# A change to a kernel

A Trainium2 kernel in raw Bass. Each change is traced through the code before it is run; then its result is given, and at the end why.

## The inputs

The reference program's inputs, by name, type and shape:

~~~text
L0_attn_hidden_states: float32 [8, 512, 128]
L0_attn_Wq: float32 [128, 128]
L0_attn_Wk: float32 [128, 128]
L0_attn_Wv: float32 [128, 128]
L0_attn_Wlr: float32 [32, 128]
L0_attn_Wg: float32 [128, 128]
L0_attn_Wo: float32 [128, 128]
L0_attn_cq: float32 [128, 4]
L0_attn_ck: float32 [128, 4]
L0_attn_cv: float32 [128, 4]
L0_attn_W_in_init: float32 [1, 4, 16, 8]
L0_attn_W_out_init: float32 [1, 4, 16, 8]
L0_attn_ln_g: float32 [8]
L0_attn_ln_b: float32 [8]
L0_ffn_W_router: float32 [8, 128]
L0_ffn_W_gate: float32 [8, 512, 128]
L0_ffn_W_up: float32 [8, 512, 128]
L0_ffn_W_down: float32 [8, 128, 512]
L1_attn_in_proj_w: float32 [128, 512]
L1_attn_conv_w: float32 [256, 1, 4]
L1_attn_conv_b: float32 [256]
L1_attn_x_proj_w: float32 [256, 96]
L1_attn_dt_proj_w: float32 [64, 256]
L1_attn_dt_proj_b: float32 [256]
L1_attn_A_log: float32 [256, 16]
L1_attn_D_param: float32 [256]
L1_attn_out_proj_w: float32 [256, 128]
L1_ffn_gate_w: float32 [128, 8]
L1_ffn_gate_b: float32 [8]
L1_ffn_w1: float32 [8, 128, 512]
L1_ffn_b1: float32 [8, 512]
L1_ffn_w2: float32 [8, 512, 128]
L1_ffn_b2: float32 [8, 128]
~~~

## The kernel

This version passes the check below. Parts that the changes do not touch are left out, as marked.

~~~python
from contextlib import ExitStack
import concourse.bass as bass
from concourse import mybir
F32 = mybir.dt.float32
BF16 = mybir.dt.bfloat16
I32 = mybir.dt.int32
U32 = mybir.dt.uint32
ALU = mybir.AluOpType
ACT = mybir.ActivationFunctionType
AX_X = mybir.AxisListType.X
P = 128
B, L, D = 8, 512, 128
T = B * L
NT = T // P
G4 = NT // 4
H, HD, DI, CH = 16, 8, 4, 16
NCH = L // CH
E = 8
F = 512
FC = F // P
CONV = 4
TILES_A = 2 * T // P + E
CAP = int(1.25 * T / E)
CT = CAP // P
DIN, NS, DTR = 256, 16, 64
XD = DTR + 2 * NS
GD = DIN // P
TPS = 3
ROUTED_STEPS = TILES_A // TPS
FIRST = 3
AFTER = FIRST + ROUTED_STEPS
SPLIT = 3 * P
PARTS = ((0, SPLIT), (SPLIT, L))
EPS = 1e-5
SKIP = 1 << 20
def bc(ap, axis, n):
    a = ap.unsqueeze(axis)
    shape = list(a.shape)
    shape[axis] = n
    return a.broadcast_to(shape)
def flat(a):
    return a if len(a.shape) == 2 else a.rearrange("p a b -> p (a b)") if len(a.shape) == 3 else a.rearrange("p a b c -> p (a b c)")
class Region:
    def __init__(self, tile):
        self.cols, self.at = flat(tile), 0
    def take(self, *shape):
        n = 1
        for s in shape:
            n *= s
        a = self.cols[:, self.at:self.at + n]
        self.at += n
        assert self.at <= self.cols.shape[1]
        if len(shape) == 2:
            a = a.rearrange("p (a b) -> p a b", a=shape[0])
        if len(shape) == 3:
            a = a.rearrange("p (a b c) -> p a b c", a=shape[0], b=shape[1])
        return a
class Order:
    def __init__(self, eng, sem):
        self.eng, self.sem, self.base, self.n = eng, sem, 0, 0
    def mark(self, ins):
        self.n += 1
        ins.then_inc(self.sem, 1)
        return self.n
    def wait(self, n=None):
        n = self.n if n is None else n
        v = self.base + n
        self.eng.wait_ge(self.sem, v)
    def link(self, ins):
        self.mark(ins)
        self.wait()
    def loop(self, c, first, per):
        self.base, self.n = c * per + first, 0
    def end(self, first, per, trips):
        assert self.n == per, (self.n, per)
        self.base, self.n = first + per * trips, 0
    def total(self):
        return self.base + self.n
def build(nc, d):
    with ExitStack() as ctx:
        def sb(name, shape, dt=F32):
            return ctx.enter_context(nc.sbuf_tensor(name, shape, dt))
        def sem(name):
            return ctx.enter_context(nc.semaphore(name))
        def dram(name, shape):
            return nc.dram_tensor(name, shape, F32).ap()
        qkv_scr = dram("qkv_scr", [3, P, T])
        lr_scr = dram("lr_scr", [2 * H, T])
        o_scr = [dram(f"o_scr{n}", [B * H, HD * (hi - lo)]) for n, (lo, hi) in enumerate(PARTS)]
        slots_x = dram("slots_x", [TILES_A * P, D])
        slots_y = dram("slots_y", [TILES_A * P, D])
        slots_x1 = dram("slots_x1", [E * CAP, D])
        slots_y1 = dram("slots_y1", [E * CAP, D])
        bc_scr = dram("bc_scr", [2 * 2 * NS, L])
        ps = ctx.enter_context(nc.psum_tensor("ps", [P, 8, 512], F32))
        ident = sb("ident", [P, P])
        upper = sb("upper", [P, P])
        ones = sb("ones", [P, P])
        iota_e = sb("iota_e", [P, E])
        iota_t = sb("iota_t", [P, TILES_A])
        first_of_e = sb("first_of_e", [P, E, NT])
        x = sb("x", [P, NT, D])
        xn = sb("xn", [P, NT, D])
        xnT = sb("xnT", [P, T])
        stats = sb("stats", [P, NT, 6])
        mv = sb("mv", [P, NT, 2])
        rstd = sb("rstd", [P, NT])
        wproj = sb("wproj", [P, 4 * P])
        wlr = sb("wlr", [P, 2 * H])
        wo = sb("wo", [P, D])
        taps = sb("taps", [P, 3, CONV])
        ln_gb = sb("ln_gb", [P, 2])
        wrt = sb("wrt", [P, E])
        wg_a = sb("wg_a", [P, E * F])
        wu_a = sb("wu_a", [P, E * F])
        wd_a = sb("wd_a", [P, E * FC * D])
        cv = sb("cv", [P, 4, L])
        gateT = sb("gateT", [P, T])
        K = sb("K", [P, HD, L])
        V = sb("V", [P, HD, L])
        Q = sb("Q", [P, HD, L])
        O = sb("O", [P, HD, L])
        nrm = sb("nrm", [P, 2, L])
        LR = sb("LR", [P, 2, L])
# ... lines 125 to 139 left out
            def __init__(self, tile):
                r = Region(tile)
                self.lg, self.mask, self.rank, self.keep = (r.take(NT, E) for _ in range(4))
                self.oh, self.prod = (r.take(2, NT, E) for _ in range(2))
                self.tot, self.inc = (r.take(E, NT) for _ in range(2))
                self.rest = r
# ... lines 146 to 149 left out
        TMP = xnT[:].rearrange("p (e t) -> p e t", e=HD)
# ... lines 151 to 158 left out
        LZ = r.take(2, L)
        PP = r.take(2 * DI, CH, HD)
        PQ = r.take(HD, DI, CH)
        SC, CS = r.take(DI * HD, CH + 1), r.take(DI * HD, CH + 1)
        EK, EQ = r.take(DI, CH), r.take(DI, CH)
        VV = r.take(2, HD * CH)
        r = Region(LZ)
        OP = r.take(DI, HD, CH)
# ... lines 167 to 173 left out
        def group_tiles(g):
            k, half = groups[g]
            return [4 * b + k for b in range(4 * half, 4 * half + 4)]
        def by_group(a, g):
            k, half = groups[g]
            return a.rearrange("p (b k) c -> p k b c", k=4)[:, k, 4 * half:4 * half + 4, :]
        def oT_of(g):
            k, half = groups[g]
            n, at = (0, k * P) if k < 3 else (1, 0)
            return oT[n][:, 4 * half:4 * half + 4, at:at + P], gate_bt[:, 4 * half:4 * half + 4, k * P:(k + 1) * P]
        X = sb("X", [P, 2 * DI * HD])
        r = Region(wproj[:])
        KK, VC = r.take(2 * CH, HD), r.take(CH, HD)
        WI, WO = sb("WI", [P, 2, DI * HD]), sb("WO", [P, 2, DI * HD])
        MK, MQ, ZK, ZQ = (sb(n, [P, CH]) for n in ("MK", "MQ", "ZK", "ZQ"))
        M2, M3, Z2, Z3 = (sb(n, [P, 2 * DI]) for n in ("M2", "M3", "Z2", "Z3"))
        GR = sb("GR", [P, 4, DI * HD])
# ... lines 191 to 217 left out
        def c_rows(c):
            return c_later if c else c_first
        yT1 = xgT1
        y1_first = K[:].rearrange("p e t -> p (e t)").rearrange("p (i c) -> p i c", c=D)
        def dA(k):
            return (dA_near, dA_far)[k // 4 % 2][:, k % 4, :]
# ... lines 224 to 349 left out
        PIECES = 14
        NCU = 3 * B
        ZEROED = 16 * (TILES_A // 4 + E * CAP // (4 * P))
        def since(eng, s, v):
            if not (isinstance(v, int) and v <= 0):
                eng.wait_ge(s, v)
        LAST = B - 1
        LAST_ORDER = (0, 1, 4, 5, 6, 2, 3, 7)
        def own(c):
            return c in (0, LAST)
        def product(c, g, n):
            if n < 0:
                c, n = c - 1, n + NS
            if own(c):
                return (own_g0, own_g1)[g], (NS if c else 0) + n + 1
            return (yc_ready, yc_g1_ready)[g], (c - 1) * NS + n + 1
        UNITS = NS // 2 + 1
        def units(c):
            return NS if own(c) else UNITS
        def units_before(c):
            return NS + (c - 1) * UNITS if c else 0
        def unit_ready(c, u):
            if own(c):
                return product(c, 1, u)
            if u < UNITS - 2:
                return y_paired, (c - 1) * (UNITS - 2) + u + 1
            return product(c, 1, u + NS - UNITS)
        def piece_units(c, n):
            if own(c):
                return ()
            twice = (2, 11, 13) if c <= 4 else (11, 13)
            q = (c - 1) * 19 - max(c - 5, 0) + n + sum(m < n for m in twice)
            return (q, q + 1) if n in twice else (q,)
        def in_bank(r, g):
            return (6, 7, 7, 6)[g] if r == 0 else 7 if (r, g) == (1, 1) else 6
        def delta_bank(r, g):
            return 6 if r else 7 - g
        def pq_of(eng, c):
            return eng.tensor_tensor(PQ, bc(Q[:, :, bass.ds(c * CH, CH)], 2, DI),
                                     bc(WI[:, 1, :].rearrange("p (D e) -> p e D", D=DI), 3, CH), ALU.mult)
        def op_of(eng):
            return eng.tensor_tensor(OP, bc(EQ, 2, HD), CS.rearrange("p (D e) l -> p D e l", D=DI)[:, :, :, 1:CH + 1], ALU.mult)
        block = ctx.enter_context(nc.Block())
        @block.sync
        def _(sp):
# ... lines 395 to 403 left out
            def heads_load(b):
                for w, dst in ((1, K), (2, V), (0, Q)):
                    cu = 3 * b + w
                    sp.wait_ge(stored[cu % 4], 16 * (cu // 4 + 1))
                    sp.dma_start(dst[b * H:(b + 1) * H, :, :],
                                 qkv_scr[w].rearrange("(h e) (b t) -> b h e t", h=H, b=B)[b]).then_inc(heads_loaded, 16)
                sp.wait_ge(lr_stored[b % 2], 16 * (b // 2 + 1))
                sp.dma_start(LZ[b * H:(b + 1) * H, :, :],
                             lr_scr.rearrange("(h j) (b t) -> b h j t", h=H, b=B)[b]).then_inc(heads_loaded, 16)
# ... lines 413 to 448 left out
            def turn(n):
                lo, hi = PARTS[n]
                sp.wait_ge(o_ready, n + 1)
                sp.dma_start(o_scr[n].rearrange("p (e t) -> p e t", e=HD), O[:, :, lo:hi]).then_inc(o_stored, 16)
                sp.wait_ge(o_stored, 16 * (n + 1))
                sp.dma_start(oT[n], o_scr[n].rearrange("(b h) (e t) -> (h e) b t", h=H, e=HD)).then_inc(oT_loaded, 16)
            turn(0)
            sp.wait_ge(o_ps, NCH + 1)
            for g in range(4):
                sp.dma_start(x[:, 8 * g:8 * g + 8, :],
                             d["x"].rearrange("(i p) c -> p i c", p=P)[:, 8 * g:8 * g + 8, :]).then_inc(x_loaded, 16)
            turn(1)
            def expert_loads(e, k):
                sp.dma_start(w_e1[k], d["w_e1"][bass.ds(e * P, P), :]).then_inc(e1_loaded[k], 16)
                sp.dma_start(flat(w_e2[k]), d["w_e2"][:, bass.ds(e * FC * D, FC * D)]).then_inc(e1_loaded[k], 16)
                sp.dma_start(xg1[k], slots_x1[bass.ds(e * CAP, CAP), :].rearrange("(i p) c -> p i c", p=P)).then_inc(e1_loaded[k], 16)
            def expert_store(e):
                sp.wait_ge(moe_out, e * PIECES + PIECES)
                sp.dma_start(slots_y1[bass.ds(e * CAP, CAP), :].rearrange("(i p) c -> p i c", p=P), yg1).then_inc(y1_stored, 16)
            def bc_store(r):
                sp.wait_ge(xd_copied, r + 1)
                sp.dma_start(bc_scr[2 * NS * (r % 2):2 * NS * (r % 2 + 1), :], xd1[DTR:XD, :]).then_inc(bc_stored, 16)
            def b_load(c, q):
                if q == 0:
                    sp.wait_ge(bc_stored, 16 * (c + 1))
                since(sp, b_used, c * NS + 2 * q - 2)
                pair = bc_scr.rearrange("(q n) t -> q (n t)", n=2)
                at = NS * (c % 2) + q
                sp.dma_start(b_rows[:, 2 * (q % 2):2 * (q % 2) + 2, :].rearrange("p n t -> p (n t)"),
                             pair[at:at + 1, :].partition_broadcast(P).rearrange("p o t -> p (o t)")).then_inc(b_loaded[q % 2], 16)
            def c_load(c, q):
                if q == 0:
                    sp.wait_ge(bc_stored, 16 * (c + 1))
                if 4 * c + q >= 2:
                    sp.wait_ge(*product(c, 1, 4 * q - 5))
                four = bc_scr.rearrange("(q n) t -> q (n t)", n=4)
                at = NS // 2 * (c % 2) + NS // 4 + q
                sp.dma_start(c_rows(c)[:, 4 * (q % 2):4 * (q % 2) + 4, :].rearrange("p n t -> p (n t)"),
                             four[at:at + 1, :].partition_broadcast(P).rearrange("p o t -> p (o t)")).then_inc(c_loaded[q % 2], 16)
# ... lines 488 to 524 left out
        def _(pool):
# ... lines 526 to 550 left out
            def scatter(lo, hi):
                for i in range(lo, hi):
                    for j in range(2):
                        pool.indirect_dma_start(out=slots_x, out_offset=bass.IndirectOffsetOnAxis(ap=sl_put[:, j, i:i + 1], axis=0),
                                                in_=xn[:, i, :], in_offset=None).then_inc(scattered, 16)
            tiles_before = NT // 2 - 2
            scatter(0, tiles_before)
            for c in range(FIRST):
                pool.wait_ge(rec_k, c + 1)
                scatter(tiles_before + (NT - tiles_before) * c // FIRST, tiles_before + (NT - tiles_before) * (c + 1) // FIRST)
            def q_product(c):
                pool.wait_ge(p3_ready, c)
                pool.wait_ge(q_ps, c)
                pq_of(pool, c).then_inc(pq_ready, 1)
            def o_product(c):
                pool.wait_ge(qh_ready, c + 1)
                pool.wait_ge(o_ps, c + 1)
                op_of(pool).then_inc(op_ready, 1)
            q_product(FIRST)
            with pool.Fori(FIRST, AFTER - 1) as c:
                o_product(c)
                q_product(c + 1)
            o_product(AFTER - 1)
            q_product(AFTER)
            def gather(lo, hi):
                for i in range(lo, hi):
                    for j, dst in enumerate((xn[:], xnT[:].rearrange("p (i c) -> p i c", c=D))):
                        pool.indirect_dma_start(out=dst[:, i, :], out_offset=None, in_=slots_y,
                                                in_offset=bass.IndirectOffsetOnAxis(ap=sl_put[:, j, i:i + 1], axis=0)
                                                ).then_inc(y_gathered[i // 4], 16)
            for k in range(TPS):
                pool.wait_ge(y_stored[k], 16 * (ROUTED_STEPS + 1))
            beside = 5
            for c in range(AFTER, NCH - 1):
                gather(beside * (c - AFTER), beside * (c - AFTER) + 2)
                o_product(c)
                q_product(c + 1)
                gather(beside * (c - AFTER) + 2, beside * (c + 1 - AFTER))
            gather(beside * (NCH - 1 - AFTER), NT)
            for g in range(G4):
                pool.wait_ge(y_gathered[g], 16 * 8)
            pool.wait_ge(slots_ready, 2)
            pool.wait_ge(xn_ready, 2 * NT)
            for i in range(NT):
                for j in range(2):
                    pool.indirect_dma_start(out=slots_x1, out_offset=bass.IndirectOffsetOnAxis(ap=sl_put[:, j, i:i + 1], axis=0),
                                            in_=xn[:, i, :], in_offset=None, bounds_check=E * CAP - 1,
                                            oob_is_err=False).then_inc(scattered1, 16)
            def delta_sum(r, s, g):
                pool.wait_ge(sp_log, r * GD + (g + 1))
                pool.tensor_tensor(del1[s][:, g, :], del1[s][:, g, :], sp1[:, g, :], ALU.add).then_inc(delta_ready, 1)
            def delta_h(r, s, g):
                pool.wait_ge(delta_ready, r * GD + (g + 1))
                pool.tensor_tensor(dh1[s][:, g, :], del1[s][:, g, :], h1[s][:, g, :], ALU.mult).then_inc(dh_made, 1)
# ... lines 605 to 648 left out
        def _(pe):
            pe.wait_ge(consts_ready, 6)
            def logits(layer, tiles, w):
                for i in tiles:
                    m = pe.matmul(ps[:, logit_bank[layer], i * E:(i + 1) * E], xnT[:, i * P:(i + 1) * P], w, start=True, stop=True)
                return m
            def ranks(layer):
                pe.wait_ge(mask_ready, layer + 1)
                mk = route[layer].mask.rearrange("p i e -> p (i e)")
                pe.matmul(ps[:, rank_bank[layer], 0:NT * E], upper[:], mk, start=True, stop=True).then_inc(ranks_ps, 1)
                pe.matmul(ps[:, logit_bank[layer], 0:NT * E], ones[:], mk, start=True, stop=True).then_inc(ranks_ps, 1)
# ... lines 660 to 686 left out
            def xg_T(c, k):
                pe.wait_ge(xg_loaded[k], c * 16 - (FIRST - 1) * 16)
                since(pe, y_copied, c * TPS - FIRST * TPS + (k - 2))
                pe.transpose(ps[:, 0, 0:P], xg[:, k, :], ident[:]).then_inc(xg_used, 1)
            def up(c, k):
                n0 = c * TPS - FIRST * TPS
                off = pe.value_load(texp_i[0:1, bass.ds(n0 + k, 1)], min_val=0, max_val=(E - 1) * F)
                pe.wait_ge(xgT_copied, n0 + (k + 1))
                pe.matmul(ps[:, 1 + 2 * k, :], xgT[:, k, :], wg_a[:, bass.ds(off, F)], start=True, stop=True).then_inc(gu_ps, 1)
                pe.matmul(ps[:, 2 + 2 * k, :], xgT[:, k, :], wu_a[:, bass.ds(off, F)], start=True, stop=True).then_inc(gu_ps, 1)
            def hid_T(c, k):
                pe.wait_ge(hid_ready, c * TPS - FIRST * TPS + (k + 1))
                for f in range(FC):
                    t = pe.transpose(ps[:, 1 + 2 * k, f * P:(f + 1) * P], hid[:, k, f * P:(f + 1) * P], ident[:])
                t.then_inc(hidT_ps, 1)
            def down(c, k):
                n0 = c * TPS - FIRST * TPS
                off = pe.value_load(texp_i[0:1, bass.ds(n0 + k, 1)], min_val=0, max_val=(E - 1) * F)
                pe.wait_ge(hidT_copied, n0 + (k + 1))
                pe.wait_ge(y_copied, n0 + (k + 1))
                for f in range(FC):
                    m = pe.matmul(ps[:, 0, 0:D], hidT[:, k, f * P:(f + 1) * P],
                                  wd_a[:, bass.ds(off + f * D, D)], start=(f == 0), stop=(f == FC - 1))
                m.then_inc(y_ps, 1)
            def q_sums(c, lo, hi):
                if lo == 0:
                    pe.wait_ge(pq_ready, c + 1)
                    pe.wait_ge(o_copied, c + 1)
                for e in range(lo, hi):
                    m = pe.matmul(ps[:, 7, 0:DI * CH], ident[:], PQ[:, e, :, :], start=(e == 0), stop=(e == HD - 1))
                if hi == HD:
                    m.then_inc(q_ps, 1)
            def o_sums(c):
                pe.wait_ge(op_ready, c + 2)
                for r in range(DI):
                    m = pe.matmul(ps[:, 7, 0:HD * CH], ident[:], OP[:, r, :, :], start=(r == 0), stop=(r == DI - 1))
                m.then_inc(o_ps, 1)
            def step(c, here, before=False, after=False):
                if here:
                    xg_T(c, 2)
                if before:
                    hid_T(c - 1, 2)
                q_sums(c, 0, 4)
                if before:
                    down(c - 1, 2)
                if here:
                    up(c, 2)
                q_sums(c, 4, HD)
                for k in range(2):
                    if after:
                        xg_T(c + 1, k)
                    if here:
                        hid_T(c, k)
                        down(c, k)
                    if after:
                        up(c + 1, k)
                    if k == 0:
                        o_sums(c)
            with pe.Fori(0, FIRST - 1) as c:
                step(c, False)
            step(FIRST - 1, False, after=True)
            step(FIRST, True, after=True)
            with pe.Fori(FIRST + 1, AFTER - 1) as c:
                step(c, True, before=True, after=True)
            step(AFTER - 1, True, before=True)
            def over_e(a, bank, n):
                for e in range(HD):
                    m = pe.matmul(ps[:, bank, 0:n], ident[:], a[:, e, :], start=(e == 0), stop=(e == HD - 1))
                return m
            def o_mean(n, bank):
                lo, hi = PARTS[n]
                pe.wait_ge(o_copied, hi // CH + 1)
                over_e(O[:, :, lo:hi], bank, hi - lo).then_inc(o_mean_ps, 1)
            def o_variance(n, bank):
                lo, hi = PARTS[n]
                pe.wait_ge(o_squared, n + 1)
                over_e(o_sq[:, :, 0:hi - lo], bank, hi - lo).then_inc(o_var_ps, 1)
            def attention_out(g):
                pe.wait_ge(oT_ready, g + 1)
                a = oT_of(g)[0]
                for j in range(4):
                    m = pe.matmul(ps[:, group_bank[g], j * P:(j + 1) * P], a[:, j, :], wo[:], start=True, stop=True)
                m.then_inc(s_ps, 1)
            def turn(g):
                pe.wait_ge(xn_ready, NT + 4 * g + 4)
                pe.wait_ge(s_used, g + 1)
                for j, i in enumerate(group_tiles(g)):
                    t = pe.transpose(ps[:, group_bank[g], j * P:(j + 1) * P], xn[:, i, :], ident[:])
                t.then_inc(xnT_ps, 1)
            def route_group(g):
                pe.wait_ge(xnT_copied, G4 + g + 1)
                m = logits(1, group_tiles(g), w_rt1)
                if g == G4 - 1:
                    m.then_inc(logits_ps, 1)
            o_mean(0, 1)
            step(AFTER, False, before=True)
            o_variance(0, 2)
            for c in range(AFTER + 1, NCH - 1):
                step(c, False)
            for g in range(6):
                attention_out(g)
            step(NCH - 1, False)
            o_mean(1, 0)
            o_variance(1, 7)
            pe.wait_ge(w1_loaded, 16 * N_W1)
            for g in range(G4):
                turn(g)
                if g >= 1:
                    route_group(g - 1)
                if g == 3:
                    attention_out(6)
                    attention_out(7)
            route_group(G4 - 1)
            def piece(q):
                e, p = divmod(q, PIECES)
                k = e % 2
                if p == 0:
                    pe.wait_ge(e1_loaded[k], 48 * (e // 2 + 1))
                since(pe, moe_out, q)
                bank = ps[:, 7, :]
                if p < 2:
                    for i in range(4 * p, min(4 * p + 4, CT)):
                        m = pe.transpose(bank[:, (i % 4) * P:(i % 4 + 1) * P], xg1[k][:, i, :], ident[:])
                elif p < 10:
                    f, half = divmod(p - 2, 2)
                    m = pe.matmul(bank[:, 0:CAP // 2], w_e1[k][:, f * P:(f + 1) * P],
                                  xgT1[:, half * (CAP // 2):(half + 1) * (CAP // 2)], start=True, stop=True)
                elif p < 12:
                    half = p - 10
                    for f in range(FC):
                        m = pe.matmul(bank[:, 0:CAP // 2], w_e2[k][:, f, :],
                                      hid1[:, f, half * (CAP // 2):(half + 1) * (CAP // 2)], start=(f == 0), stop=(f == FC - 1))
                else:
                    for i in range(4 * (p - 12), min(4 * (p - 12) + 4, CT)):
                        m = pe.transpose(bank[:, (i % 4) * D:(i % 4 + 1) * D], yT1[:, i * P:(i + 1) * P], ident[:])
                m.then_inc(moe_ps, 1)
            def inner(r, g):
                bank = ps[:, in_bank(r, g), :]
                if g < GD:
                    for sh in range(CONV):
                        m = pe.matmul(bank[:, sh:L], w_cv[:, CONV - 1 - sh, g * P:(g + 1) * P], xnT[:, r * L:(r + 1) * L - sh],
                                      start=(sh == 0), stop=(sh == CONV - 1))
                else:
                    m = pe.matmul(bank, w_inp[:, g * P:(g + 1) * P], xnT[:, r * L:(r + 1) * L], start=True, stop=True)
                m.then_inc(inp_ps, 1)
            def low_rank(r, s):
                pe.wait_ge(h1_ready, r * GD + GD)
                for g in range(GD):
                    m = pe.matmul(ps[0:XD, 6, :], w_x1[:, g, :], h1[s][:, g, :], start=(g == 0), stop=(g == GD - 1))
                m.then_inc(xd_ps, 1)
            def delta(r, g):
                pe.matmul(ps[:, delta_bank(r, g), :], w_dt1[0:DTR, g * P:(g + 1) * P], xd1[0:DTR, :], start=True, stop=True).then_inc(dl_ps, 1)
            def sum_g0(c, n):
                if n == 0:
                    since(pe, s1_copied, c)
                pe.wait_ge(*product(c, 0, n))
                pe.matmul(ps[:, 4, :], ident[:], yc_g0[:, n % 4, :], start=(n == 0), stop=(n == NS - 1)).then_inc(y0_used, 1)
            def sum_g1(c, u):
                pe.wait_ge(*unit_ready(c, u))
                pe.matmul(ps[:, 5, :], ident[:], yo_g1[(units_before(c) + u) % 3], start=(u == 0), stop=(u == units(c) - 1)).then_inc(y1_used, 1)
            def skip(c, s, g):
                if c == 0 and g == 0:
                    pe.wait_ge(diag_ready, GD)
                pe.matmul(ps[:, 4 + g, :], d_diag[g], h1[s][:, g, :], start=False, stop=False)
            def last_sums(c, n):
                if own(c):
                    sum_g1(c, NS - 2 + n)
                else:
                    for u in ((UNITS - 3, UNITS - 2), (UNITS - 1,))[n]:
                        sum_g1(c, u)
                sum_g0(c, NS - 2 + n)
            def out_proj(c, s):
                pe.wait_ge(yt_ready, c * GD + GD)
                for j in range(4):
                    for g in range(GD):
                        m = pe.matmul(ps[:, 4, j * D:(j + 1) * D], res1[s][:, g, j * P:(j + 1) * P], w_o1[:, g, :], start=(g == 0), stop=(g == GD - 1))
                m.then_inc(s1_ps, 1)
            def row(c, s):
                t = 1 - s
                r, r2 = c + 1, c + 2
                each = {4: (0, 1), 5: (2, 3), **{n: (n - 2,) for n in range(6, NS)}}
                pairs = {n: (n // 2 - 2,) for n in range(4, NS, 2)}
                for n in range(NS):
                    now = piece_units(c, n)
                    if n < 2 and c:
                        last_sums(c - 1, n)
                    if n == 3 and c:
                        out_proj(c - 1, t)
                    for m in each.get(n, ()):
                        sum_g0(c, m)
                    if now:
                        piece(now[0])
                    for u in (each if own(c) else pairs).get(n, ()):
# ... lines 880 to 928 left out
        def _(act):
# ... lines 930 to 939 left out
            def silu(cu):
                act.wait_ge(conv_done, cu + 1)
                act.activation(cv[:, cu % 4, :], cv[:, cu % 4, :], ACT.Silu).then_inc(silu_done, 1)
# ... lines 943 to 976 left out
            def xT(c, k):
                act.wait_ge(xg_used, c * TPS - (FIRST * TPS - k - 1))
                act.activation(xgT[:, k, :], ps[:, 0, 0:P], ACT.Copy).then_inc(xgT_copied, 1)
            def silu_gate(c, k):
                act.wait_ge(gu_ps, c * (2 * TPS) - (FIRST * 2 * TPS - 2 * k - 1))
                act.activation(th[:, k, :], ps[:, 1 + 2 * k, :], ACT.Silu).then_inc(gate_silu, 1)
            def hT(c, k):
                act.wait_ge(hidT_ps, c * TPS - (FIRST * TPS - k - 1))
                act.activation(hidT[:, k, :], ps[:, 1 + 2 * k, :], ACT.Copy).then_inc(hidT_copied, 1)
            def y(c, k):
                act.wait_ge(y_ps, c * TPS - (FIRST * TPS - k - 1))
                act.wait_ge(y_stored[k], c * 16 - (FIRST - 1) * 16)
                act.activation(yg[:, k, :], ps[:, 0, 0:D], ACT.Copy).then_inc(y_copied, 1)
            def o_copy(c):
                act.wait_ge(o_ps, c + 2)
                act.activation(O[:, :, bass.ds(c * CH, CH)], ps[:, 7, 0:HD * CH].rearrange("p (d l) -> p d l", d=HD), ACT.Copy).then_inc(o_copied, 1)
            def packed(a, c, n):
                return a[:, :, bass.ds(c * CH, n * CH)].rearrange("p e t -> p t e")
            def step(c, here, before=False, after=False, start=False, last=False, early=None, late=None):
                def exp(t, ready, done, scale=1.0):
                    act.wait_ge(ready, c + 1)
                    act.activation(t, t, ACT.Exp, scale=scale).then_inc(done, 1)
                if start:
                    exp(E3[:, DI:2 * DI, :], rec_3, exp_3, temper)
                else:
                    exp(E3, rec_3, exp_3, temper)
                exp(EK, rec_k, exp_k)
                if not start:
                    o_copy(c - 1)
                if before:
                    y(c - 1, 1)
                if here:
                    xT(c, 2)
                if before:
                    hT(c - 1, 2)
                if not last:
                    act.activation(VC, packed(V, c, 1), ACT.Copy).then_inc(v_packed, 1)
                    act.activation(KK, packed(K, c, 2), ACT.Copy).then_inc(k_packed, 1)
                if before:
                    y(c - 1, 2)
                if here:
                    act.preload_act_table(ACT.Silu)
                    for k in range(TPS):
                        silu_gate(c, k)
                    act.preload_act_table(ACT.Exp)
                if early:
                    early()
                if not last:
                    exp(E2, rec_2, exp_2, temper)
                if after:
                    xT(c + 1, 0)
                exp(EQ, rec_q, exp_q)
                if here:
                    hT(c, 0)
                if not last:
                    act.activation(VV.rearrange("p j (e l) -> p e j l", e=HD),
                                   V[:, :, bass.ds(c * CH, 2 * CH)].rearrange("p e (j l) -> p e j l", j=2), ACT.Copy).then_inc(v_pair, 1)
                if here:
                    y(c, 0)
                if after:
                    xT(c + 1, 1)
                if here:
                    hT(c, 1)
                if late:
                    late()
            step(0, False, start=True)
            with act.Fori(1, FIRST - 1) as c:
                step(c, False)
            step(FIRST - 1, False, after=True)
            step(FIRST, True, after=True)
            with act.Fori(FIRST + 1, AFTER - 1) as c:
                step(c, True, before=True, after=True)
            step(AFTER - 1, True, before=True)
            def o_square(n):
                lo, hi = PARTS[n]
                act.wait_ge(o_centred, n + 1)
                act.activation(o_sq[:, :, 0:hi - lo], O[:, :, lo:hi], ACT.Square).then_inc(o_squared, 1)
            def o_deviation(n):
                lo, hi = PARTS[n]
                act.wait_ge(o_var, n + 1)
                act.activation(nrm[:, 0, lo:hi], nrm[:, 0, lo:hi], ACT.Sqrt).then_inc(o_root, 1)
            def first_deviation():
                act.preload_act_table(ACT.Sqrt)
                o_deviation(0)
                act.preload_act_table(ACT.Exp)
            def oT_scale(gs):
                for g in gs:
                    act.wait_ge(oT_loaded, 16 * (g // 6 + 1))
                    a = oT_of(g)[0]
                    act.activation(a, a, ACT.Identity, scale=ln_gb[:, 0:1], bias=ln_gb[:, 1:2]).then_inc(oT_scaled, 1)
            def decay_rates():
                act.wait_ge(w1_loaded, 16 * N_W1)
                o.link(act.activation(a_neg, a_neg, ACT.Exp))
                o.link(act.activation(a_neg, a_neg, ACT.Copy, scale=-1.0))
            step(AFTER, False, before=True, late=lambda: o_square(0))
            step(AFTER + 1, False, early=first_deviation)
            step(AFTER + 2, False, early=decay_rates, late=lambda: oT_scale(range(6)))
            step(AFTER + 3, False)
            step(NCH - 1, False, last=True)
            o_copy(NCH - 1)
            def mix_silus(gs):
                for g in gs:
                    act.wait_ge(mix_ready, g + 1)
                    v = xn[:, 4 * g:4 * g + 4, :]
                    act.activation(v, v, ACT.Silu).then_inc(mix_silu, 1)
            def ln_root(g):
                act.wait_ge(ln_var, g + 2)
                v = by_group(rstd[:].unsqueeze(2), g)
                act.activation(v, v, ACT.Sqrt).then_inc(ln_std, 1)
            def xnT_copy(g):
                k, half = groups[g]
                act.wait_ge(xnT_ps, G4 + g + 1)
                act.activation(xnT[:].rearrange("p (b k t) -> p k b t", b=B, k=4)[:, k, 4 * half:4 * half + 4, :],
                               ps[:, group_bank[g], :].rearrange("p (b t) -> p b t", b=4), ACT.Copy).then_inc(xnT_copied, 1)
            act.preload_act_table(ACT.Silu)
            mix_silus(range(4))
            o_square(1)
            mix_silus(range(4, G4))
            act.preload_act_table(ACT.Sqrt)
            o_deviation(1)
            ln_root(0)
            ln_root(1)
            xnT_copy(0)
            ln_root(2)
            xnT_copy(1)
            ln_root(3)
            xnT_copy(2)
            ln_root(4)
            oT_scale((6, 7))
            xnT_copy(3)
            ln_root(5)
            xnT_copy(4)
            xnT_copy(5)
            ln_root(6)
            ln_root(7)
            xnT_copy(6)
            xnT_copy(7)
            act.wait_ge(logits_ready, 2)
            act.activation(route[1].lg, route[1].lg, ACT.Exp).then_inc(probs_ready, 1)
            def piece(q):
                e, p = divmod(q, PIECES)
                act.wait_ge(moe_ps, q + 1)
                bank = ps[:, 7, :]
                if p < 2:
                    w = min(4, CT - 4 * p) * P
                    i = act.activation(xgT1[:, 4 * p * P:4 * p * P + w], bank[:, 0:w], ACT.Copy)
                elif p < 10:
                    f, half = divmod(p - 2, 2)
                    i = act.activation(hid1[:, f, half * (CAP // 2):(half + 1) * (CAP // 2)], bank[:, 0:CAP // 2], ACT.Relu,
                                       bias=b_e1[:, e, f:f + 1])
                elif p < 12:
                    half = p - 10
                    i = act.activation(yT1[:, half * (CAP // 2):(half + 1) * (CAP // 2)], bank[:, 0:CAP // 2], ACT.Identity,
                                       bias=b_e2[:, e:e + 1])
                else:
                    w = min(4, CT - 4 * (p - 12))
                    if p == 12:
                        act.wait_ge(y1_stored, 16 * (e + 1))
                    i = act.activation(yg1[:, 4 * (p - 12):4 * (p - 12) + w, :], bank[:, 0:w * D].rearrange("p (i c) -> p i c", c=D), ACT.Copy)
                i.then_inc(moe_out, 1)
            def taps1(r, s, g):
                act.wait_ge(inp_ps, r * (2 * GD) + (g + 1))
                act.activation(h1[s][:, g, :], ps[:, in_bank(r, g), :], ACT.Identity, bias=conv_b1[:, g:g + 1]).then_inc(conv1_done, 1)
            def silu_res(r, s, g):
                act.wait_ge(inp_ps, r * (2 * GD) + (GD + g + 1))
                act.activation(res1[s][:, g, :], ps[:, in_bank(r, GD + g), :], ACT.Silu).then_inc(res_ready, 1)
            def silus(r, s):
                silu_res(r, s, 0)
                for g in range(GD):
                    act.wait_ge(conv1_done, r * GD + (g + 1))
                    act.activation(h1[s][:, g, :], h1[s][:, g, :], ACT.Silu).then_inc(h1_ready, 1)
                silu_res(r, s, 1)
            def xd_copy(r, s):
                act.wait_ge(xd_ps, r + 1)
                since(act, bc_stored, 16 * r)
                act.activation(xd1[0:XD, :], ps[0:XD, 6, :], ACT.Copy).then_inc(xd_copied, 1)
            def softplus_parts(r, s, g):
                act.wait_ge(dl_ps, r * GD + (g + 1))
                act.activation(sp1[:, g, :], ps[:, delta_bank(r, g), :], ACT.Abs, bias=dt_b1[:, g:g + 1]).then_inc(sp_abs, 1)
                act.activation(del1[s][:, g, :], ps[:, delta_bank(r, g), :], ACT.Relu, bias=dt_b1[:, g:g + 1]).then_inc(sp_ready, 1)
            def softplus_exp(r, s):
                for g in range(GD):
                    act.wait_ge(sp_abs, r * GD + (g + 1))
                    act.activation(sp1[:, g, :], sp1[:, g, :], ACT.Exp, scale=-1.0).then_inc(sp_exp, 1)
            def softplus_log(r, s):
                for g in range(GD):
                    act.wait_ge(sp_exp, r * GD + (g + 1))
                    act.activation(sp1[:, g, :], sp1[:, g, :], ACT.Ln, bias=1.0).then_inc(sp_log, 1)
            def decays(c, s, n):
                if n == 0:
                    act.wait_ge(delta_ready, c * GD + GD)
                for g in range(GD):
                    k = GD * n + g
                    since(act, scanned, c * (GD * NS) + (k - 7))
                    act.activation(dA(k), del1[s][:, g, :], ACT.Exp, scale=a_neg[:, g, n:n + 1]).then_inc(dA_ready, 1)
# ... lines 1172 to 1199 left out
            def dh_copy(r, s, g):
                act.wait_ge(dh_made, r * GD + (g + 1))
                since(act, (inject0, b_used)[g], r * NS)
                act.activation(ps[:, 2 + g, :], dh1[s][:, g, :], ACT.Copy).then_inc(dh_ready, 1)
            def s1_copy(c):
                act.wait_ge(s1_ps, c + 1)
                act.activation(s1[:, bass.ds(c * L, L)], ps[:, 4, :], ACT.Copy).then_inc(s1_copied, 1)
# ... lines 1207 to 1222 left out
            def scale(g):
                act.wait_ge(y1_gathered[g], 16 * 8)
                for j, dst in enumerate((y1_first, xnT[:].rearrange("p (i c) -> p i c", c=D))):
                    for i in range(4 * g, 4 * g + 4):
                        a = act.activation(dst[:, i, :], dst[:, i, :], ACT.Copy, scale=w12[:, j, i:i + 1])
                a.then_inc(y1_scaled, 1)
# ... lines 1229 to 1238 left out
        def _(dve):
            o = Order(dve, dve_order)
            tt = dve.tensor_tensor
            def layernorm():
                for i in range(NT):
                    o.mark(dve.bn_stats(stats[:, i, :], x[:, i, :]))
                o.wait()
                for i in range(NT):
                    o.mark(dve.bn_aggr(mv[:, i, :], stats[:, i, :]))
                o.wait()
                dve.tensor_scalar_add(rstd[:], mv[:, :, 1], EPS).then_inc(ln_var, 1)
                dve.wait_ge(ln_std, 1)
                o.link(dve.reciprocal(rstd[:], rstd[:]))
                for i in range(NT):
                    dve.tensor_scalar(xn[:, i, :], x[:, i, :], mv[:, i, 0:1], rstd[:, i:i + 1], ALU.subtract, ALU.mult).then_inc(xn_ready, 1)
# ... lines 1254 to 1352 left out
            def rows(a):
                return bc(a.rearrange("p d l -> p l d"), 1, DI)
            def fast(a):
                return bc(a.rearrange("p (D d) -> p D d", D=DI), 2, CH)
            def by_row(a, e):
                return bc(e, 2, HD), bc(a, 1, DI)
            def keys_of(c):
                return K[:, :, bass.ds(c * CH, CH)]
            red = dve.tensor_reduce
            over_D = lambda a: a.rearrange("p D l -> p l D")
            state = lambda a: a.rearrange("p (D e) -> p D e", D=DI)
            both = lambda a: a.rearrange("p j (D e) -> p (j D) e", D=DI)
            SK = S3[:, DI:2 * DI, :]
            steps_of = lambda a: a.rearrange("p (D e) l -> p D e l", D=DI)
            o.mark(dve.tensor_copy(WI[:, 1, :], X[:, 0:DI * HD]))
            o.wait()
# ... lines 1369 to 1375 left out
            tt(E3[:, DI:2 * DI, :], SK, bc(M3[:, DI:2 * DI], 2, CH), ALU.subtract).then_inc(rec_3, 1)
            def step(c, routed, first=False, last=False, alone=False, early=None, late=None):
                ts = bass.ds(c * CH, CH)
                kc, vc = K[:, :, ts], V[:, :, ts]
                lr_of = lambda j, c: LR[:, j, bass.ds(c * CH, 1)]
                n0 = c * TPS - FIRST * TPS
                def gated(k):
                    if not routed:
                        return
                    dve.wait_ge(gate_silu, n0 + (k + 1))
                    dve.wait_ge(gu_ps, n0 * 2 + (2 * k + 2))
                    tt(hid[:, k, :], th[:, k, :], ps[:, 2 + 2 * k, :], ALU.mult).then_inc(hid_ready, 1)
# ... lines 1388 to 1424 left out
                def q_softmax():
                    dve.wait_ge(q_ps, c + 1)
                    m_q = o.mark(red(MQ[:], ps[:, 7, 0:DI * CH].rearrange("p (D l) -> p l D", D=DI), AX_X, ALU.max))
                    o.wait(m_q)
                    tt(EQ, ps[:, 7, 0:DI * CH].rearrange("p (D l) -> p D l", D=DI), bc(MQ[:], 1, DI), ALU.subtract).then_inc(rec_q, 1)
                def q_sum():
                    dve.wait_ge(exp_q, c + 1)
                    z_q = o.mark(red(ZQ[:], over_D(EQ), AX_X, ALU.add))
                    o.wait(z_q)
                    return o.mark(dve.reciprocal(ZQ[:], ZQ[:]))
                def q_apply(r_q):
                    o.wait(r_q)
                    tt(EQ, EQ, bc(ZQ[:], 1, DI), ALU.mult).then_inc(qh_ready, 1)
                def o_product():
                    dve.wait_ge(qh_ready, c + 1)
                    dve.wait_ge(o_ps, c + 1)
                    op_of(dve).then_inc(op_ready, 1)
                if last:
                    q_softmax()
                    q_apply(q_sum())
                    o_product()
                    return
                o.wait(run)
                o.mark(dve.tensor_copy(WO[:, 0, :], CS[:, :, CH]))
                w_o = o.mark(dve.scalar_tensor_tensor(WO[:, 1, :], GR[:, 3], lr_of(1, c), CS[:, :, CH], ALU.mult, ALU.add))
                dve.wait_ge(v_packed, c + 1)
                o.wait(w_o)
                p_2 = o.mark(tt(PP, bc(VC, 1, 2 * DI), bc(both(WO[:]), 2, CH), ALU.mult))
                o.wait(p_2)
                s_2 = o.mark(red(S2, PP, AX_X, ALU.add))
                o.wait(s_2)
                m_2 = o.mark(red(M2[:], S2, AX_X, ALU.max))
                o.wait(m_2)
                tt(E2, S2, bc(M2[:], 2, CH), ALU.subtract).then_inc(rec_2, 1)
                q_softmax()
                gated(0)
                if late:
                    late()
                dve.wait_ge(exp_2, c + 1)
                z_2 = o.mark(red(Z2[:], E2, AX_X, ALU.add))
                g_2 = o.mark(tt(G2, bc(kc, 1, 2 * DI), bc(E2, 2, HD), ALU.mult))
                o.wait(z_2)
                r_2 = o.mark(dve.reciprocal(Z2[:], Z2[:]))
                q_apply(q_sum())
                o.wait(g_2)
                s_2 = o.mark(red(both(GR[:, 0:2]), G2, AX_X, ALU.add))
                if alone:
                    o_product()
                else:
                    gated(1)
                o.wait(s_2)
                n_2 = o.mark(tt(both(GR[:, 0:2]), both(GR[:, 0:2]), bc(Z2[:], 2, HD), ALU.mult))
                o.wait(n_2)
                w_1 = o.mark(dve.scalar_tensor_tensor(WI[:, 0, :], GR[:, 0], lr_of(0, c), WI[:, 1, :], ALU.mult, ALU.add))
                dve.wait_ge(pq_ready, c + 1)
                o.wait(w_1)
                w_2 = o.mark(dve.scalar_tensor_tensor(WI[:, 1, :], GR[:, 1], lr_of(0, c), WI[:, 0, :], ALU.mult, ALU.add))
                dve.wait_ge(k_packed, c + 1)
                o.wait(w_2)
                k2 = KK.rearrange("p (j l) e -> p j (l e)", j=2)
                tt(PP, bc(k2, 2, DI), bc(both(WI[:]), 2, CH), ALU.mult).then_inc(p3_ready, 1)
                dve.wait_ge(p3_ready, c + 1)
                s_3 = o.mark(red(S3, PP, AX_X, ALU.add))
                o.wait(s_3)
                m_3 = o.mark(red(M3[:], S3, AX_X, ALU.max))
                m_k = o.mark(red(MK[:], over_D(SK), AX_X, ALU.max))
                o.wait(m_k)
                tt(EK, SK, bc(MK[:], 1, DI), ALU.subtract).then_inc(rec_k, 1)
                tt(E3, S3, bc(M3[:], 2, CH), ALU.subtract).then_inc(rec_3, 1)
                gated(2)
            PER_R = PER_P = 30
            step(0, False, first=True, alone=True)
            for lo, hi, routed in ((1, FIRST, False), (FIRST, AFTER, True)):
                first, per = o.total(), PER_R if routed else PER_P
                with dve.Fori(lo, hi) as c:
                    o.loop(c, first - lo * per, per)
                    step(c, routed, alone=not routed)
                o.end(first, per, hi - lo)
            def o_centre(n):
                lo, hi = PARTS[n]
                dve.wait_ge(o_mean_ps, n + 1)
                dve.scalar_tensor_tensor(O[:, :, lo:hi], bc(ps[:, (1, 0)[n], 0:hi - lo], 1, HD), -1.0 / HD, O[:, :, lo:hi],
                                         ALU.mult, ALU.add).then_inc(o_centred, 1)
            def o_var_of(n):
                lo, hi = PARTS[n]
                dve.wait_ge(o_var_ps, n + 1)
                dve.tensor_scalar(nrm[:, 0, lo:hi], ps[:, (2, 7)[n], 0:hi - lo], 1.0 / HD, EPS, ALU.mult, ALU.add).then_inc(o_var, 1)
            def o_scale(n):
                lo, hi = PARTS[n]
                dve.wait_ge(o_root, n + 1)
                o.link(dve.reciprocal(nrm[:, 0, lo:hi], nrm[:, 0, lo:hi]))
                tt(O[:, :, lo:hi], O[:, :, lo:hi], bc(nrm[:, 0, lo:hi], 1, HD), ALU.mult).then_inc(o_ready, 1)
            def gates(gs):
                for g in gs:
                    dve.wait_ge(oT_scaled, g + 1)
                    a, gate = oT_of(g)
                    tt(a, a, gate, ALU.mult).then_inc(oT_ready, 1)
            step(AFTER, False, late=lambda: o_centre(0))
            step(AFTER + 1, False, early=lambda: o_var_of(0), late=lambda: o_scale(0))
            step(AFTER + 2, False)
            step(AFTER + 3, False, late=lambda: gates(range(6)))
            step(NCH - 1, False, last=True)
            o.wait()
            def combine(g):
                a, b2 = xn[:, 4 * g:4 * g + 4, :], xnT[:].rearrange("p (i c) -> p i c", c=D)[:, 4 * g:4 * g + 4, :]
                dve.wait_ge(y_gathered[g], 16 * 8)
                o.mark(tt(a, a, bc(w12[:, 0, 4 * g:4 * g + 4], 2, D), ALU.mult))
                o.link(tt(b2, b2, bc(w12[:, 1, 4 * g:4 * g + 4], 2, D), ALU.mult))
                tt(a, a, b2, ALU.add).then_inc(mix_ready, 1)
            def add_group(g):
                v, xs = by_group(xn[:], g), by_group(x[:], g)
                dve.wait_ge(s_ps, g + 1)
                dve.wait_ge(mix_silu, G4)
                tt(v, v, ps[:, group_bank[g], :].rearrange("p (b c) -> p b c", b=4), ALU.mult).then_inc(s_used, 1)
                dve.wait_ge(s_used, g + 1)
                return o.mark(tt(xs, xs, v, ALU.add))
            def group_stats(g, added):
                o.wait(added)
                for i in group_tiles(g):
                    o.mark(dve.bn_stats(stats[:, i, :], x[:, i, :]))
                o.wait()
                for i in group_tiles(g):
                    o.mark(dve.bn_aggr(mv[:, i, :], stats[:, i, :]))
                o.wait()
                dve.tensor_scalar_add(by_group(rstd[:].unsqueeze(2), g), by_group(mv[:], g)[:, :, 1:2], EPS).then_inc(ln_var, 1)
            def group_norm(g):
                dve.wait_ge(ln_std, g + 2)
                v = by_group(rstd[:].unsqueeze(2), g)
                o.link(dve.reciprocal(v, v))
                for i in group_tiles(g):
                    dve.tensor_scalar(xn[:, i, :], x[:, i, :], mv[:, i, 0:1], rstd[:, i:i + 1], ALU.subtract, ALU.mult).then_inc(xn_ready, 1)
            dve.wait_ge(w1_loaded, 16 * N_W1)
            tt(w_cv, cw_rows, bc(w_inp[:, 0:DIN], 1, CONV), ALU.mult).then_inc(w_cv_ready, 1)
            for g in range(3):
                combine(g)
            o_centre(1)
            for g in range(3, G4):
                combine(g)
            o_var_of(1)
            dve.wait_ge(x_loaded, 128)
            a0 = add_group(0)
            a1 = add_group(1)
            o_scale(1)
            group_stats(0, a0)
            group_stats(1, a1)
            group_norm(0)
            a = add_group(2)
            group_norm(1)
            group_stats(2, a)
            a = add_group(3)
            group_norm(2)
            group_stats(3, a)
            a = add_group(4)
            group_norm(3)
            group_stats(4, a)
            a = add_group(5)
            gates((6, 7))
            group_norm(4)
            group_stats(5, a)
            a6 = add_group(6)
            group_norm(5)
            a7 = add_group(7)
            group_stats(6, a6)
            group_stats(7, a7)
            group_norm(6)
            group_norm(7)
            dispatch(1)
            def finish(c, s):
                dve.wait_ge(y1_used, units_before(c) + units(c))
                dve.wait_ge(y0_used, c * NS + NS)
                for g in range(GD):
                    tt(res1[s][:, g, :], res1[s][:, g, :], ps[:, 4 + g, :], ALU.mult).then_inc(yt_ready, 1)
            def delta_sum(r, s, g):
                dve.wait_ge(sp_log, r * GD + (g + 1))
                tt(del1[s][:, g, :], del1[s][:, g, :], sp1[:, g, :], ALU.add).then_inc(delta_ready, 1)
            def delta_h(r, s, g):
                dve.wait_ge(delta_ready, r * GD + (g + 1))
                tt(dh1[s][:, g, :], del1[s][:, g, :], h1[s][:, g, :], ALU.mult).then_inc(dh_made, 1)
            def row(c, s):
                t = 1 - s
                r, r2 = c + 1, c + 2
                st = lambda n, g: (st_g0, st_g1)[g][:, n % 2, :]
                dBu = lambda g: ps[:, g, :]
                def inject(n, g):
                    if g == 0 and n % 2 == 0:
                        dve.wait_ge(b_loaded[n // 2 % 2], 16 * (4 * c + n // 4 + 1))
                    if n == 0:
                        dve.wait_ge(dh_ready, c * GD + (g + 1))
                    since(dve, scanned, c * (GD * NS) + (GD * (n - 1) + g + 1))
                    tt(dBu(g), ps[:, 2 + g, :], b_rows[:, n % 4, :], ALU.mult).then_inc((inject0, b_used)[g], 1)
                def scan(n, g):
                    k = GD * n + g
                    dve.wait_ge(dA_ready, c * (GD * NS) + (k + 1))
                    dve.wait_ge((inject0, b_used)[g], c * NS + (n + 1))
                    if c or n >= 2:
                        dve.wait_ge(*product(c, g, n - 2))
                    dve.tensor_tensor_scan(st(n, g), dA(k), dBu(g), 0.0, ALU.mult, ALU.add).then_inc(scanned, 1)
                def own_products(n):
                    if n % 4 == 0:
                        dve.wait_ge(c_loaded[n // 4 % 2], c * 32 + (n // 8 * 16 + 16))
                    cn = c_rows(c)[:, n % 8, :]
                    dve.wait_ge(scanned, c * (GD * NS) + (GD * n + 2))
                    since(dve, y0_used, c * NS + (n - 3))
                    tt(yc_g0[:, n % 4, :], st(n, 0), cn, ALU.mult).then_inc(own_g0, 1)
                    since(dve, y1_used, units_before(c) + n - 2)
                    tt(yo_g1[(units_before(c) + n) % 3], st(n, 1), cn, ALU.mult).then_inc(own_g1, 1)
# ... lines 1631 to 1664 left out
def host(inputs):
# ... lines 1666 to 1674 left out
    r["ln_gb"] = c(np.stack([np.tile(a["L0_attn_ln_g"], H), np.tile(a["L0_attn_ln_b"], H)], axis=1))
    st = np.concatenate([a[n][0].transpose(1, 0, 2).reshape(H, DI * HD) for n in ("L0_attn_W_in_init", "L0_attn_W_out_init")], axis=1)
    r["state0"] = c(np.tile(st, (B, 1)))
# ... lines 1678 to 1681 left out
    r["w_in1"] = c(a["L1_attn_in_proj_w"])
    rows = lambda m: c(m.reshape(GD, P, -1).transpose(1, 0, 2).reshape(P, -1))
    for n, k in (("w_x1", "x_proj_w"), ("w_o1", "out_proj_w"), ("conv_b1", "conv_b"),
                 ("dt_b1", "dt_proj_b"), ("d_1", "D_param"), ("a_log", "A_log")):
# ... lines 1686 to 1695 left out
def kernel(**inputs):
    import numpy as _np
    import concourse.bacc as _bacc
    from concourse.bass_utils import run_bass_kernel_spmd as _run
    nc = _bacc.Bacc("TRN2", target_bir_lowering=False, num_devices=1)
    arrays, d = {}, {}
    for name, a in host(inputs).items():
        arrays[f"in_{name}"] = a
        d[name] = nc.dram_tensor(f"in_{name}", a.shape, mybir.dt.from_np(a.dtype), kind="ExternalInput").ap()
    d["out"] = nc.dram_tensor("out_0_dram", (T, D), F32, kind="ExternalOutput").ap()
# ... lines 1706 to 1709 left out
~~~

## The check

Each version is built for the chip and then run in the instruction-level simulator with its race detector on. The run must end, and the outputs must be finite and agree with the reference within bounds. A version can fail by a data race, a semaphore race, a deadlock, NaN or inf, wrong values, a read of memory that it has not written, or a refusal by the build. The simulator fills memory that was never written with NaN and refuses most reads of bytes that still belong to an earlier tile.

## Change 1, to the kernel above

~~~diff
--- before.py
+++ after.py
@@ -27,7 +27,7 @@
 GD = DIN // P
 TPS = 3
 ROUTED_STEPS = TILES_A // TPS
-FIRST = 3
+FIRST = 4
 AFTER = FIRST + ROUTED_STEPS
 SPLIT = 3 * P
 PARTS = ((0, SPLIT), (SPLIT, L))
@@ -1071,7 +1071,6 @@
             step(AFTER, False, before=True, late=lambda: o_square(0))
             step(AFTER + 1, False, early=first_deviation)
             step(AFTER + 2, False, early=decay_rates, late=lambda: oT_scale(range(6)))
-            step(AFTER + 3, False)
             step(NCH - 1, False, last=True)
             o_copy(NCH - 1)
             def mix_silus(gs):
@@ -1522,8 +1521,8 @@
             step(AFTER, False, late=lambda: o_centre(0))
             step(AFTER + 1, False, early=lambda: o_var_of(0), late=lambda: o_scale(0))
             step(AFTER + 2, False)
-            step(AFTER + 3, False, late=lambda: gates(range(6)))
             step(NCH - 1, False, last=True)
+            gates(range(6))
             o.wait()
             def combine(g):
                 a, b2 = xn[:, 4 * g:4 * g + 4, :], xnT[:].rearrange("p (i c) -> p i c", c=D)[:, 4 * g:4 * g + 4, :]
~~~

### Trace

1. The hunks in order.
   - Hunk 1 sets `FIRST = 4`. It moves `AFTER`, every routed range, the pool scatter split, the gather schedule, and every wait built from `FIRST`.
   - Hunk 2 drops ACT's `step(AFTER + 3, False)`.
   - Hunk 3 drops DVE's `step(AFTER + 3, ...)`, whose `late` hook ran `gates(range(6))`. That call now stands after `step(NCH - 1, False, last=True)`. It touches `oT_scaled`, `oT_ready`, the oT tiles and the gate.

2. Constants. T = 4096, NT = 32, TILES_A = 64 + 8 = 72, ROUTED_STEPS = 24, NCH = 32. `AFTER` was 27 and is now 28. The old tail was 27, 28, 29, 30, 31; the new one is 28, 29, 30, 31. `AFTER + 2` = 30 and `NCH - 1` = 31, so ACT and DVE still run each chunk once. Removing one step on each engine matches the new constant.

3. Do the routed waits follow `FIRST`? In `xg_T`, `c * 16 - (FIRST - 1) * 16` at c = 4 gives 64 - 48 = 16, the first load's full count. At middle c = 16 it gives 208, the 13th load. At c = 27 it gives 384, the 24th. `silu_gate` at c = 4, k = 0 gives 24 - 23 = 1. `n0` is 0 at c = 4 and 69 at c = 27, so `n0 + 2` = 71 is the last tile. These shift cleanly. SP's matching loads are in left-out lines and are not judged.

4. Pool. `tiles_before` = 14. The remaining 18 tiles split at 14, 18, 23, 27, 32, so all 32 are scattered once. The tail loop runs c = 28, 29, 30 with gathers 0–5, 5–10, 10–15, then `gather(15, 32)`. Coverage is complete, and each group of four still yields 8 increments of 16. `o_product` covers c = 4..30; DVE makes its own at 0..3 (`alone`) and 31 (`last`). Together that is 32.

5. DVE order counting. The first loop covers 1..3 and the second 4..27, each passing `first - lo * per` as base. At c = lo the base is `first`, and `o.end` uses `hi - lo` trips. The counting closes.

6. Does the first part of O finish in time for `o_centre(0)`? `o_mean(0, 1)` waits `o_copied` for 384 / 16 + 1 = 25. Step 28 is later than chunk 23, and later copies start at column 27 * 16 = 432 or beyond, outside 0..383. No overlap there.

7. ACT's tail. Step 29 runs `first_deviation` early, waiting `o_var` 1. DVE gives that in its step 29 `early`. DVE's `o_scale(0)` in the same step raises `o_ready` to 1, and SP's `turn(0)` then raises `oT_loaded` to 16. ACT's step 30 runs `oT_scale(range(6))` and raises `oT_scaled` to 6. The inputs of `gates(range(6))` are therefore available without DVE's step 31.

8. Who needs the outputs of those gates? PE's unchanged tail is: `step(AFTER, ...)` = 28, the loop over 29 and 30, then `for g in range(6): attention_out(g)`, then `step(NCH - 1, False)`. `attention_out(0)` begins with `pe.wait_ge(oT_ready, g + 1)`, so it needs `oT_ready` >= 1. The increment is in `gates`: `tt(a, a, gate, ALU.mult).then_inc(oT_ready, 1)`. DVE previously issued it in step 30; it now issues it only after step 31.

9. Can DVE leave step 31 first? With `last` true it calls `q_softmax()`, which does `dve.wait_ge(q_ps, c + 1)`, that is `q_ps` >= 32. PE raises `q_ps` once per `q_sums(c, 4, HD)`. Steps 0..30 give exactly 31. The 32nd comes from PE's `step(NCH - 1, False)`, which stands after all six `attention_out` calls in PE's stream.

10. The cycle is therefore closed: PE waits at `attention_out(0)` for `oT_ready` 1; DVE waits in step 31 for `q_ps` 32; each increment is behind the other's wait. Could another engine supply either? ACT's `oT_scale` increments only `oT_scaled`, and Pool's `q_product(31)` increments `pq_ready`, not `q_ps`. The printed `turn(0)` on SP touches `o_stored` and `oT_loaded`. The Trainium skill's architecture overview says engines have their own instruction streams and synchronize only through semaphores, so neither stream skips its blocked wait. The PE reorder window covers LDWEIGHTS only, by the TensorE page, and does not bring a later matmul's increment past this wait.

11. Remaining effects. ACT's step 31 would stall at `rec_q` 32, and its later `o_copy(31)` never runs. SP waits for `o_ps` 33 before loading x. These are consequences of the same stop. No shape or memory size changed.

12. Weighing. The shifted constants trace consistently in the printed lines, and no race shows ahead of the tail. The moved `gates(range(6))` makes a PE–DVE wait cycle on every schedule, so the forecast is a deadlock around chunk 31.

Verdict before the run: it deadlocks (chance of passing: 2 in 100).

### Result

The version deadlocked.

~~~text
DeadlockException: Deadlock detected!
simulate(): machine quiescent with 57 timeline(s) still parked — deadlock:
  core 0 I-1087: parked on SemWait { wait: SyncWait { sync_type: semaphore, id: 139, ant_name: Some("slots_ready"), wait_mode: sem_ge_imm, wait_value: Some(2), wait_reg: None }, receive_overhead_ns: 8 }
  core 0 I-306: parked on SemWait { wait: SyncWait { sync_type: semaphore, id: 157, ant_name: Some("o_ps"), wait_mode: sem_ge_imm, wait_value: Some(33), wait_reg: None }, receive_overhead_ns: 0 }
  core 0 I-3198: parked on SemWait { wait: SyncWait { sync_type: semaphore, id: 184, ant_name: Some("oT_ready"), wait_mode: sem_ge_imm, wait_value: Some(1), wait_reg: None }, receive_overhead_ns: 29 }
[cut]
~~~

## Trying a fix

Steps 8 to 10 already found this fault: PE parks at `attention_out(0)` on `oT_ready` 1, and the wait for `o_ps` 33 follows from it. With PE's order kept, `gates(range(6))` must run before DVE's last step waits for `q_ps` 32, yet after step 30, beside whose end ACT scales the tiles.

~~~diff
--- before.py
+++ after.py
@@ -1522,6 +1522,6 @@
             step(AFTER + 1, False, early=lambda: o_var_of(0), late=lambda: o_scale(0))
             step(AFTER + 2, False)
+            gates(range(6))
             step(NCH - 1, False, last=True)
-            gates(range(6))
             o.wait()
             def combine(g):
~~~

DVE finishes step 30, which gives ACT and Pool all their step 30 inputs. ACT's `oT_scale(range(6))` then raises `oT_scaled` to 6, the gates raise `oT_ready` to 6, and PE passes to its last step and gives `q_ps` 32. The gates take no mark in `dve_order`, so no count moves. The remaining risk is a left-out line whose schedule or overlay depends on `FIRST`, past the point the failed run reached. Chance of passing: 88 in 100.

The patched version passed the check.

The run confirms that all chunks and the tail finish with `FIRST = 4`; the patched version was not run on a chip. The patch cures the fault and gives up only the gates' place after the last step. "yet after step 30" is too strict: the hook `late=lambda: gates(range(6))` on `step(AFTER + 2, False)` would also do by the printed waits, since `rec_q` is raised before `late`.

## Why change 1 failed

The deciding rule comes from the code's waits, together with the architecture page of the Trainium skill: each engine has its own instruction stream, synchronized only by semaphores. In the starting kernel the gates ran in DVE's step 30, before its step 31, so the same PE order was safe. A chip would hang too, though that was not run; the TensorE page's reorder window pulls only LDWEIGHTS ahead.

The trace in hindsight. The forecast was right, and steps 8 to 10 decided it. Recounted: splits 14, 18, 23, 27, 32; `n0` = 69 at c = 27; 27 Pool products plus 5 on DVE make 32; `o_copied` 25. Step 11's account of SP agrees with I-306, and step 8's wait with I-3198. Its ACT stall at `rec_q` 32 is not in the printed part of the message, but follows from the code. Step 3 left SP's routed loads open, as they are in left-out lines; the patched version keeps `FIRST = 4`, which settles that doubt for the check. The trace named no second fault, and the patched run showed none.

To carry over. When a call that raises a semaphore moves past a step on one engine, find the engine that waits for it and check that this waiter does not stand before the work which the passed step itself needs.
